# Prologue and drain rescheduling on the Scalar and Vector engines: early activation-table use, earlier weight splitting and high parts, and a reordered last two steps

A Trainium2 kernel in raw Bass, reviewed for correctness before it was run.

## The reference

~~~python
import numpy as np
import jax
import jax.numpy as jnp
def _softmax(x, axis=-1):
    return jax.nn.softmax(x, axis=axis)
def _gelu(x):
    return jax.nn.gelu(x, approximate=True)
def _silu(x):
    return jax.nn.silu(x)
def _sigmoid(x):
    return jax.nn.sigmoid(x)
def _layernorm(x, axis=-1, eps=1e-05):
    m = jnp.mean(x, axis=axis, keepdims=True)
    v = jnp.var(x, axis=axis, keepdims=True)
    return (x - m) / jnp.sqrt(v + eps)
def _scatter_add(tgt, idx, src, axis=0):
    return tgt.at[idx].add(src)
def _segment_sum(src, seg, n):
    return jax.ops.segment_sum(src, seg, n)
kernel_name = 'mk_seq_preln_d1_jaxref_r8_3473b1'
def setup_inputs(seed: int=0):
    np.random.seed(seed)
    _w = jnp.asarray
    def _L0_attn_setup():
        import jax, jax.numpy as jnp
        import numpy as np
        EPS = 1e-12
        HEADS = 16
        DIM_KEYS = 16
        DIM_VALUES = 64
        def l2norm(t):
            n = jnp.linalg.norm(t, axis=-1, keepdims=True)
            return t / jnp.maximum(n, EPS)
        def tanh_norm(t):
            n = jnp.linalg.norm(t, axis=-1, keepdims=True)
            return jnp.tanh(n) * (t / jnp.maximum(n, EPS))
        def split_heads(x, h):
            b, n, hd = x.shape
            return x.reshape(b, n, h, hd // h).transpose(0, 2, 1, 3)
        key = jax.random.key(seed)
        k1, k2, k3, k4 = jax.random.split(key, 4)
        b, n, dim = (4, 256, 128)
        dim_inner = (DIM_KEYS + DIM_VALUES) * HEADS
        tokens = jax.random.normal(k1, (b, n, dim), dtype=jnp.float32)
        Wqg = jax.random.normal(k2, (dim, dim_inner), dtype=jnp.float32) * dim ** (-0.5)
        Wkv = jax.random.normal(k3, (dim, dim_inner), dtype=jnp.float32) * dim ** (-0.5)
        Wout = jax.random.normal(k4, (DIM_VALUES * HEADS, dim), dtype=jnp.float32) * (DIM_VALUES * HEADS) ** (-0.5)
        return {'tokens': tokens, 'Wqg': Wqg, 'Wkv': Wkv, 'Wout': Wout}
    _L0_attn_in = _L0_attn_setup()
    def _L0_ffn_setup():
        import jax, jax.numpy as jnp
        import numpy as np
        H = 128
        M = 64
        E = 16
        TOP_K = 4
        N_GROUP = 4
        TOPK_GROUP = 2
        SCALE = 2.5
        B, S = (2, 128)
        def _gate(x2d, gate_kernel, gate_bias):
            n = x2d.shape[0]
            logits = jnp.dot(x2d.astype(jnp.float32), gate_kernel.astype(jnp.float32))
            scores = jax.nn.sigmoid(logits)
            scores_for_choice = scores + gate_bias
            group_scores = scores_for_choice.reshape(n, N_GROUP, E // N_GROUP)
            top2 = jax.lax.top_k(group_scores, k=2)[0]
            group_sum = jnp.sum(top2, axis=-1)
            group_idx = jax.lax.top_k(group_sum, k=TOPK_GROUP)[1]
            group_mask = jnp.zeros_like(group_sum).at[jnp.arange(n)[:, None], group_idx].set(1.0)
            score_mask = jnp.repeat(group_mask[:, :, None], E // N_GROUP, axis=2).reshape(n, E)
            masked_scores = jnp.where(score_mask > 0, scores_for_choice, 0.0)
            topk_weight, topk_idx = jax.lax.top_k(masked_scores, k=TOP_K)
            topk_weight = topk_weight / (jnp.sum(topk_weight, axis=-1, keepdims=True) + 1e-20)
            topk_weight = topk_weight * SCALE
            return (topk_idx, topk_weight)
        key = jax.random.key(seed)
        ks = jax.random.split(key, 9)
        sc_h = 1.0 / np.sqrt(H)
        sc_m = 1.0 / np.sqrt(M)
        return {'hidden_states': jax.random.normal(ks[0], (B, S, H), jnp.float32), 'gate_kernel': jax.random.normal(ks[1], (H, E), jnp.float32) * sc_h, 'gate_bias': jax.random.normal(ks[2], (E,), jnp.float32) * 0.01, 'w_gate': jax.random.normal(ks[3], (E, H, M), jnp.float32) * sc_h, 'w_up': jax.random.normal(ks[4], (E, H, M), jnp.float32) * sc_h, 'w_down': jax.random.normal(ks[5], (E, M, H), jnp.float32) * sc_m, 'sw_gate': jax.random.normal(ks[6], (H, 2 * M), jnp.float32) * sc_h, 'sw_up': jax.random.normal(ks[7], (H, 2 * M), jnp.float32) * sc_h, 'sw_down': jax.random.normal(ks[8], (2 * M, H), jnp.float32) * (1.0 / np.sqrt(2 * M))}
    _L0_ffn_in = _L0_ffn_setup()
    _d = {'L0_attn_tokens': _L0_attn_in['tokens'], 'L0_attn_Wqg': _L0_attn_in['Wqg'], 'L0_attn_Wkv': _L0_attn_in['Wkv'], 'L0_attn_Wout': _L0_attn_in['Wout'], 'L0_ffn_gate_kernel': _L0_ffn_in['gate_kernel'], 'L0_ffn_gate_bias': _L0_ffn_in['gate_bias'], 'L0_ffn_w_gate': _L0_ffn_in['w_gate'], 'L0_ffn_w_up': _L0_ffn_in['w_up'], 'L0_ffn_w_down': _L0_ffn_in['w_down'], 'L0_ffn_sw_gate': _L0_ffn_in['sw_gate'], 'L0_ffn_sw_up': _L0_ffn_in['sw_up'], 'L0_ffn_sw_down': _L0_ffn_in['sw_down']}
    _x0 = _d['L0_attn_tokens']
    _d['L0_attn_tokens'] = jax.random.normal(jax.random.fold_in(jax.random.key(seed), 1), (16, 256, 128), dtype=_x0.dtype)
    del _x0
    return _d
def reference(L0_attn_tokens, L0_attn_Wqg, L0_attn_Wkv, L0_attn_Wout, L0_ffn_gate_kernel, L0_ffn_gate_bias, L0_ffn_w_gate, L0_ffn_w_up, L0_ffn_w_down, L0_ffn_sw_gate, L0_ffn_sw_up, L0_ffn_sw_down):
    def _L0_attn_ref(tokens, Wqg, Wkv, Wout):
        import jax, jax.numpy as jnp
        import numpy as np
        EPS = 1e-12
        HEADS = 16
        DIM_KEYS = 16
        DIM_VALUES = 64
        def l2norm(t):
            n = jnp.linalg.norm(t, axis=-1, keepdims=True)
            return t / jnp.maximum(n, EPS)
        def tanh_norm(t):
            n = jnp.linalg.norm(t, axis=-1, keepdims=True)
            return jnp.tanh(n) * (t / jnp.maximum(n, EPS))
        def split_heads(x, h):
            b, n, hd = x.shape
            return x.reshape(b, n, h, hd // h).transpose(0, 2, 1, 3)
        qg = split_heads(tokens @ Wqg, HEADS)
        kv = split_heads(tokens @ Wkv, HEADS)
        queries, gates = (qg[..., :DIM_KEYS], qg[..., DIM_KEYS:])
        keys, values = (kv[..., :DIM_KEYS], kv[..., DIM_KEYS:])
        queries, keys, values = (l2norm(queries), l2norm(keys), l2norm(values))
        sim = jnp.einsum('bhid,bhjd->bhij', queries, keys)
        attn = jnp.square(jax.nn.relu(sim))
        aggr = jnp.einsum('bhij,bhjd->bhid', attn, values)
        out = tanh_norm(aggr) * jnp.tanh(jax.nn.silu(gates))
        b, h, n, d = out.shape
        out = out.transpose(0, 2, 1, 3).reshape(b, n, h * d)
        return out @ Wout
    def _L0_ffn_ref(hidden_states, gate_kernel, gate_bias, w_gate, w_up, w_down, sw_gate, sw_up, sw_down):
        import jax, jax.numpy as jnp
        import numpy as np
        H = 128
        M = 64
        E = 16
        TOP_K = 4
        N_GROUP = 4
        TOPK_GROUP = 2
        SCALE = 2.5
        B, S = (2, 128)
        def _gate(x2d, gate_kernel, gate_bias):
            n = x2d.shape[0]
            logits = jnp.dot(x2d.astype(jnp.float32), gate_kernel.astype(jnp.float32))
            scores = jax.nn.sigmoid(logits)
            scores_for_choice = scores + gate_bias
            group_scores = scores_for_choice.reshape(n, N_GROUP, E // N_GROUP)
            top2 = jax.lax.top_k(group_scores, k=2)[0]
            group_sum = jnp.sum(top2, axis=-1)
            group_idx = jax.lax.top_k(group_sum, k=TOPK_GROUP)[1]
            group_mask = jnp.zeros_like(group_sum).at[jnp.arange(n)[:, None], group_idx].set(1.0)
            score_mask = jnp.repeat(group_mask[:, :, None], E // N_GROUP, axis=2).reshape(n, E)
            masked_scores = jnp.where(score_mask > 0, scores_for_choice, 0.0)
            topk_weight, topk_idx = jax.lax.top_k(masked_scores, k=TOP_K)
            topk_weight = topk_weight / (jnp.sum(topk_weight, axis=-1, keepdims=True) + 1e-20)
            topk_weight = topk_weight * SCALE
            return (topk_idx, topk_weight)
        orig_shape = hidden_states.shape
        x = hidden_states.reshape(-1, orig_shape[-1])
        topk_idx, topk_weight = _gate(x, gate_kernel, gate_bias)
        onehot = (topk_idx[:, :, None] == jnp.arange(E)[None, None, :]).astype(topk_weight.dtype)
        combine = jnp.einsum('nke,nk->ne', onehot, topk_weight)
        g = jnp.einsum('nh,ehm->enm', x, w_gate)
        u = jnp.einsum('nh,ehm->enm', x, w_up)
        inter = jax.nn.silu(g) * u
        y_e = jnp.einsum('enm,emh->enh', inter, w_down)
        y = jnp.einsum('ne,enh->nh', combine, y_e)
        shared = jnp.dot(jax.nn.silu(jnp.dot(x, sw_gate)) * jnp.dot(x, sw_up), sw_down)
        return (y + shared).reshape(orig_shape)
    x = L0_attn_tokens
    x = x + _L0_attn_ref(_layernorm(x, axis=-1), L0_attn_Wqg, L0_attn_Wkv, L0_attn_Wout)
    x = x + _L0_ffn_ref(_layernorm(x, axis=-1), L0_ffn_gate_kernel, L0_ffn_gate_bias, L0_ffn_w_gate, L0_ffn_w_up, L0_ffn_w_down, L0_ffn_sw_gate, L0_ffn_sw_up, L0_ffn_sw_down)
    return x
_drawn_inputs = setup_inputs
def setup_inputs(seed=0):
    import zlib
    import numpy as np
    out = dict(_drawn_inputs(seed))
    spreads = {}
    factors = {}
    for name, (base, spread) in spreads.items():
        noise = np.random.default_rng([zlib.crc32(name.encode()), seed]).standard_normal(out[name].shape)
        drawn = base * np.exp(spread * noise) if base else spread * noise
        out[name] = jnp.asarray(drawn.astype(out[name].dtype))
    for name, factor in factors.items():
        out[name] = (out[name] * factor).astype(out[name].dtype)
    return out
~~~

## The kernel before

This version passed the check below.

Parts that the change does not touch are left out, as marked.

~~~python
from contextlib import ExitStack
import concourse.bass as bass
from concourse import mybir
F32 = mybir.dt.float32
F32R = mybir.dt.float32r
I32 = mybir.dt.int32
ALU = mybir.AluOpType
ACT = mybir.ActivationFunctionType
AX = mybir.AxisListType
P = 128
EPS_LN = 1e-5
TINY = 1e-35
INV_EPS = 1e12
RSQRT_MAGIC = 1597463007.0
SCALE = 2.5
REPLACED = -3.0e38
SENTINEL = -2.0e38
def kernel_body(nc, tokens, Wqg, Wkv, Wout, gate_kernel, gate_bias,
                               w_gate, w_up, w_down, sw_gate, sw_up, sw_down, out):
    B, N, D = tokens.shape
    E, _, M = w_gate.shape
    T = N // P
    DV = 64
    H = Wout.shape[0] // DV
    DK = Wqg.shape[1] // H - DV
    NP = H // 2
    EC = E // 2
    FC = EC + 1
    NG = 4
    EG = E // NG
    TOP_K = 4
    HK = H * DK
    HV = H * DV
    SLOTS = NP
    assert D == P and T == 2 and DK == 16 and 2 * M == P and 2 * DV == P and H == E == 16 and FC == 9
    SKIP = ("-", "skip", 0)
    FILL = [
# ... lines 38 to 48 left out
    ORDER = [job for slot in FILL for job in slot]
    assert len(FILL) == SLOTS and len(ORDER) % 4 == 0
    OFFSET = {"L": 2, "P": 1, "A": 0, "O": -1, "F": -2}
    JOBS = {"xT": 1, "qk": 2, "v": 4, "g": 4, "tr": NP, "ones": 1, "nT": 1, "rT": 1, "rB": 4, "y": 2,
# ... lines 53 to 55 left out
    ALL = set(OFFSET)
    FIRST_STEP, LOOP_FROM, LOOP_TO, LAST_STEP = -2, 4, B - 2, B + 1
    assert all(stages(s) == ALL for s in range(LOOP_FROM - 1, LOOP_TO)) and (LOOP_TO - LOOP_FROM) % 2 == 0
    with ExitStack() as ctx:
        def sb(name, shape, dt=F32):
            return ctx.enter_context(nc.sbuf_tensor(name, shape, dt))
        def sem(name):
            return ctx.enter_context(nc.semaphore(name))
# ... lines 64 to 77 left out
        RAW = 2 * (HK + HV) + 2 * FC * P
# ... lines 79 to 110 left out
        NS = T * S3
# ... lines 112 to 123 left out
        EB = E + 8
# ... lines 125 to 130 left out
        ps_s = [ctx.enter_context(nc.psum_tensor(f"ps_s{k}", [P, 512], F32)) for k in range(2)]
        ps_a = [ctx.enter_context(nc.psum_tensor(f"ps_a{k}", [P, 512], F32)) for k in range(2)]
        ps_f = [ctx.enter_context(nc.psum_tensor(f"ps_f{k}", [P, 512], F32)) for k in range(4)]
# ... lines 134 to 156 left out
        def run_steps(eng, step):
# ... lines 158 to 162 left out
            for s in range(LOOP_TO, LAST_STEP + 1):
                step(s, s % 2, stages(s), s)
        def wait(eng, semaphore, value):
            if not isinstance(value, int) or value > 0:
                eng.wait_ge(semaphore, value)
        def at_most(value, most):
            return min(value, most) if isinstance(value, int) else value
        def broadcast(ap, shape, at):
            return ap.unsqueeze(at).broadcast_to(shape)
        def squares_at(j):
# ... lines 173 to 182 left out
        def _(sp):
# ... lines 184 to 200 left out
            sp.dma_start(bias[:], gate_bias.rearrange("(a e) -> a e", a=1).broadcast_to([P, E])).then_inc(c_loaded, 16)
            def step(s, q, on, at):
                if "L" in on and "A" in on:
                    sp.wait_ge(x_kept, s + 1)
                    sp.wait_ge(ln1_ready, s + 1)
                    load_x(s + 2, q)
                if "F" in on:
                    sp.wait_ge(read["y2"], (s - 1) * 2)
                    sp.dma_start(out[s - 2].rearrange("(t p) d -> p t d", p=P), o_sb[:])\
                      .then_inc(out_stored, 16)
            run_steps(sp, step)
            sp.wait_ge(out_stored, 16 * B)
        @block.gpsimd
        def _(pool):
            n = [0]
            def built(ins):
                n[0] += 1
                ins.then_inc(consts_pool, 1)
                pool.wait_ge(consts_pool, n[0])
            built(pool.memset(ident[:], 0.0))
            built(pool.affine_select(out=ident[:], in_=ident[:], compare_op=ALU.not_equal, fill=1.0, base=0,
# ... lines 222 to 229 left out
            built(pool.affine_select(out=view, in_=view, compare_op=ALU.not_equal, fill=1.0, base=0,
                                     pattern=[[-2, 2], [-32, 4], [-1, 2]], channel_multiplier=1))
            def step(s, q, on, at):
                for k in range(SLOTS):
                    if "A" in on:
                        for h in (2 * k, 2 * k + 1):
                            wait(pool, values_done, 8 * s + (h - 4) // 2 + 1)
                            pool.wait_ge(relu_done, 16 * s + h + 1)
                            pool.tensor_tensor(p[h % 4][:], r[h % 2][:], r[h % 2][:], ALU.mult).then_inc(probs_done, 1)
                    if "P" in on:
                        b = s + 1
                        if k in (2, 3):
                            t = k - 2
                            wait(pool, done["tr"], 8 * b)
                            for part in range(2):
                                pool.wait_ge(qk_hi, 4 * b + 2 * t + part + 1)
# ... lines 246 to 257 left out
        def _(pe):
            pe.wait_ge(consts_pool, 7)
            pe.wait_ge(consts_dve, 2)
            weights = {"qk": 2, "v": 3, "g": 4, "gu": 6, "lg": 7, "y": 7, "y2": 7}
            def three(dst, stat, mov):
                pe.matmul(dst, stat[0], mov[0], start=True, stop=False)
                pe.matmul(dst, stat[0], mov[1], start=False, stop=False)
                return pe.matmul(dst, stat[1], mov[0], start=False, stop=True)
            def filler(stage, kind, j, s, q, at):
                b = s + OFFSET[stage]
                ps = bank[(kind, j)]
                pb = 1 - q
                if at is not None and kind in weights:
                    pe.wait_ge(w_lo, weights[kind])
                tok = [slice(t * P, (t + 1) * P) for t in range(T)]
                if kind == "xT":
# ... lines 274 to 322 left out
                elif kind == "x2T":
                    pe.wait_ge(ln2_ready, b + 1)
                    for t in range(T):
                        last = pe.transpose(ps[:, tok[t]], xn2[:, t, :], ident[:])
                elif kind == "lg":
                    pe.wait_ge(x2h_ready, b + 1)
                    pe.wait_ge(read["x2T"], b + 1)
                    for t in range(T):
                        pe.matmul(ps[:, t * E:(t + 1) * E], x2h[:, tok[t]].bitcast(F32), wroute[:], start=True, stop=False)
                        last = pe.matmul(ps[:, t * E:(t + 1) * E], x2l[:, tok[t]].bitcast(F32), wroute[:],
                                         start=False, stop=True)
                elif kind == "gu":
                    cols = slice(j * P, (j + 1) * P)
                    three(ps[:, 0:N], (weg[0][:, cols], weg[1][:, cols]), (x2h[:], x2l[:]))
                    last = three(ps[:, N:2 * N], (weu[0][:, cols], weu[1][:, cols]), (x2h[:], x2l[:]))
                else:
                    pe.wait_ge(read["cB"], 4 * b + 4)
                    for c in range(FC):
                        last = pe.matmul(ps[:, 0:D], it[:, c, tok[j]], wdown[:, c, :],
                                         start=(c == 0), stop=(c == FC - 1))
                last.then_inc(done[kind], 1)
            def wait_for_bank(n, s, at):
                m, d = n - 4, 0
                while True:
                    if m < 0:
                        m, d = m + len(ORDER), d - 1
                    stage, kind, j = ORDER[m]
                    if stage in (ALL if at is None else stages(at + d)):
                        break
                    if at is not None and at + d < FIRST_STEP:
                        return
                    m -= 4
                wait(pe, read[kind], (s + d + OFFSET[stage]) * JOBS[kind] + j + 1)
            def step(s, q, on, at):
                n = 0
                for k in range(SLOTS):
                    if "A" in on:
                        if k == 0:
                            pe.wait_ge(read["tr"], 8 * s + 8)
                        for t in range(T):
                            for e in range(2):
                                if t == 0:
                                    wait(pe, relu_done, 16 * s + 2 * k + e - 1)
                                rows = slice(64 * e, 64 * e + 64)
                                last = pe.matmul(ps_s[e][:, t * N:(t + 1) * N],
                                                 qkt[q][rows, k, N + t * P:N + (t + 1) * P], qkt[q][rows, k, 0:N],
                                                 start=True, stop=True)
                                if t == T - 1:
                                    last.then_inc(scores_done, 1)
                    for stage, kind, j in FILL[k]:
                        if stage in on:
                            wait_for_bank(n, s, at)
                            filler(stage, kind, j, s, q, at)
                        n += 1
                    if "A" in on:
                        wait(pe, aw_done, 8 * s + k - 1)
                        if k == 0:
                            pe.wait_ge(v_normed, 4 * s + 4)
                        for t in range(T):
                            for e in range(2):
                                h = 2 * k + e
                                if t == 0:
                                    pe.wait_ge(probs_done, 16 * s + h + 1)
                                last = pe.matmul(ps_a[k % 2][64 * e:64 * e + 64, 0:N],
                                                 v[q][:, t, h * DV:(h + 1) * DV], p[h % 4][:, t * N:(t + 1) * N],
                                                 start=(t == 0), stop=(t == T - 1))
                        last.then_inc(values_done, 1)
            run_steps(pe, step)
        @block.scalar
        def _(act):
            act.wait_ge(w_loaded[0], 32)
            gq = big[:, 0:HK + HV].rearrange("p (h c) -> p h c", h=H)
            kv = big[:, HK + HV:2 * (HK + HV)].rearrange("p (h c) -> p h c", h=H)
            base = 2 * (HK + HV)
            def heads(w, c):
                return w.rearrange("p (h c) -> p h c", c=c)
            act.activation(heads(wqk[0][:, 0:HK], DK), gq[:, :, 0:DK], ACT.Copy).then_inc(w_hi, 1)
            act.activation(heads(wqk[0][:, HK:2 * HK], DK), kv[:, :, 0:DK], ACT.Copy).then_inc(w_hi, 1)
            act.activation(heads(wv[0][:], DV), kv[:, :, DK:], ACT.Copy).then_inc(w_hi, 1)
            act.activation(heads(wg[0][:], DV), gq[:, :, DK:], ACT.Copy).then_inc(w_hi, 1)
            act.wait_ge(consts_dve, 2)
            def expert_weights():
                act.wait_ge(w_loaded[1], 32)
                act.activation(weg[0][:], big[:, base:base + FC * P], ACT.Copy).then_inc(w_hi, 1)
                act.wait_ge(w_loaded[2], 32)
                act.activation(weu[0][:], big[:, base + FC * P:base + 2 * FC * P], ACT.Copy).then_inc(w_hi, 1)
            def high_parts(t, s):
                b = s + 1
                wait(act, done["tr"], 8 * b)
                act.wait_ge(read["qk"], 2 * b + t + 1)
                for part in range(2):
                    hi, _, whole = slots_of(part, t)
                    act.activation(hi, whole, ACT.Copy).then_inc(qk_hi, 1)
            def gates(j, s, q):
                b = s + 1
                dst = wt[1 - q][:, 2 * j:2 * j + 2, :]
                act.wait_ge(read["g"], 4 * b + j + 1)
                act.activation(dst, dst, ACT.Tanh).then_inc(gate_ready, 1)
            def evacuate(stage, kind, j, s, q):
                b = s + OFFSET[stage]
                pq = 1 - q
                ps = bank[(kind, j)]
                count = b * JOBS[kind] + j + 1
                if kind == "xT":
                    wait(act, done["g"], 4 * b)
                    act.wait_ge(done[kind], count)
                    act.activation(xh[:], ps[:, 0:N], ACT.Copy).then_inc(xh_ready, 1)
                elif kind == "qk":
                    wait(act, qk_lo, 4 * b)
                    act.wait_ge(done[kind], count)
                    act.activation(qk[:, j, :], ps[:, 0:2 * HK], ACT.Copy).then_inc(read[kind], 1)
                elif kind == "v":
                    if j == 0:
                        wait(act, values_done, 8 * (b - 1))
                    act.wait_ge(done[kind], count)
                    act.activation(v[pq][:, j // 2, (j % 2) * 512:(j % 2 + 1) * 512], ps[:], ACT.Copy)
                    wait(act, sums_done, 6 * b + j)
                    act.activation(squares_at(j + 2), ps[:], ACT.Square).then_inc(read[kind], 1)
                elif kind == "g":
                    if j == 0:
                        wait(act, aw_done, 8 * (b - 1))
                    act.wait_ge(done[kind], count)
                    dst = wt[pq][:, 2 * j:2 * j + 2, :]
                    act.activation(dst, ps[:].rearrange("p (c n) -> p c n", n=N), ACT.Silu).then_inc(read[kind], 1)
                elif kind == "tr":
                    if j == 0:
                        wait(act, scores_done, 16 * (b - 1))
                    act.wait_ge(done[kind], count)
                    act.activation(qkt[pq][:, j, :], ps[:], ACT.Copy).then_inc(read[kind], 1)
                elif kind == "ones":
                    wait(act, read["y2"], 2 * (b - 1))
                    act.wait_ge(done[kind], count)
                    act.activation(n2row[pq], ps[:, 0:N], ACT.Copy).then_inc(read[kind], 1)
                elif kind in ("rT", "cT"):
                    if kind == "rT":
                        wait(act, done["cB"], 4 * (b - 1))
                    else:
                        act.wait_ge(done["rB"], at_most(4 * (b + 2), 4 * B))
                    act.wait_ge(done[kind], count)
                    act.activation(rt[:], ps[0:2 * H, 0:N], ACT.Copy).then_inc(read[kind], 1)
                elif kind == "x2T":
                    wait(act, done["gu"], FC * b)
                    act.wait_ge(done[kind], count)
                    act.activation(x2h[:], ps[:, 0:N], ACT.Copy).then_inc(x2h_ready, 1)
                elif kind == "lg":
                    act.wait_ge(done[kind], count)
                    act.activation(th[:], ps[:, 0:T * E], ACT.Tanh, scale=0.5).then_inc(read[kind], 1)
                elif kind == "gu":
                    wait(act, read["gu"], FC * b + j - 1)
                    act.wait_ge(done[kind], count)
                    act.activation(sg[j % 2][:], ps[:, 0:N], ACT.Silu).then_inc(silu_done, 1)
            def step(s, q, on, at):
                for k in range(SLOTS):
                    if "A" in on:
                        for h in (2 * k, 2 * k + 1):
                            wait(act, probs_done, 16 * s + h - 1)
                            act.wait_ge(scores_done, 16 * s + h + 1)
                            act.activation(r[h % 2][:], ps_s[h % 2][:], ACT.Relu).then_inc(relu_done, 1)
                    if ("A" in on and k > 0) or ("O" in on and k == 0):
                        pair, b = (k - 1, s) if k > 0 else (NP - 1, s - 1)
                        if pair == 0:
                            wait(act, done["ones"], s)
                            if at == 0:
                                act.wait_ge(w_lo, 6)
                        act.wait_ge(values_done, 8 * b + pair + 1)
                        act.activation(a2[:, pair, :], ps_a[pair % 2][:, 0:N], ACT.Square).then_inc(a2_done, 1)
                    if k == 3 and "O" in on:
                        act.wait_ge(n_ready, s)
                        act.activation(nn[:], nn[:], ACT.Tanh).then_inc(tanh_n, 1)
                    for stage, kind, j in FILL[k]:
                        if stage in on:
                            evacuate(stage, kind, j, s, q)
                        if (kind, j) in (("gu", 2), ("gu", 5)) and "P" in on:
                            high_parts(j // 3, s)
                    for stage, kind, j in FILL[k - 1] if k > 0 else ():
                        if kind == "g" and stage in on:
                            gates(j, s, q)
                if at == -1:
                    expert_weights()
            run_steps(act, step)
        @block.vector
        def _(dve):
            class Chain:
                def __init__(self, semaphore, per, b):
                    self.semaphore, self.per, self.b, self.n = semaphore, per, b, 0
                def __call__(self, ins, apart=False):
                    self.n += 1
                    assert self.n <= self.per
                    ins.then_inc(self.semaphore, 1)
                    dve.wait_ge(self.semaphore, self.b * self.per + self.n)
                    if apart:
                        dve.memset(carrier[:], 0.0)
                def end(self):
                    assert self.n == self.per, self.n
            def seed(link, tiles):
                m, y = tiles["m"][:], tiles["y"][:]
                link(dve.tensor_single_scalar(y.bitcast(I32), m.bitcast(I32), 1, ALU.logical_shift_right))
                link(dve.tensor_scalar(y.bitcast(I32), y.bitcast(I32), -1.0, RSQRT_MAGIC, ALU.mult, ALU.add))
            def newton(link, tiles):
                m, y, t = tiles["m"][:], tiles["y"][:], tiles["t"][:]
                link(dve.tensor_tensor(t, y, y, ALU.mult))
                link(dve.scalar_tensor_tensor(out=t, in0=t, scalar=-0.5, in1=m, op0=ALU.mult, op1=ALU.mult))
                link(dve.scalar_tensor_tensor(out=y, in0=t, scalar=1.5, in1=y, op0=ALU.add, op1=ALU.mult))
            RS_OPS = 11
            LN_OPS, NORM_OPS, P_OPS, O_OPS, F_OPS = RS_OPS, RS_OPS + 1, 2, 4, 21
            def row_stats(link, x, st, mv, part):
# ... lines 529 to 533 left out
                link(last)
                link(dve.tensor_scalar(ln["m"][:, part * T:part * T + T], mv[:, :, 1], EPS_LN, None, ALU.add))
            def normed_rows(x, mv, part, dst, ready):
                for t in range(T):
# ... lines 538 to 541 left out
            def built(ins):
                n[0] += 1
                ins.then_inc(consts_dve, 1)
                dve.wait_ge(consts_dve, n[0])
            dve.wait_ge(consts_pool, 7)
            dve.tensor_copy(sel[:], selraw)
            dve.memset(ones32[:], 0.0)
# ... lines 549 to 561 left out
            def rest(k, w, raw, c):
                dve.wait_ge(w_hi, k)
                lo, hi = w[1], w[0]
                if c:
                    lo, hi = lo.rearrange("p (h c) -> p h c", c=c), hi.rearrange("p (h c) -> p h c", c=c)
                dve.tensor_tensor(lo, raw, hi.bitcast(F32), ALU.subtract).then_inc(w_lo, 1)
            def projection_weights():
                rest(1, [w[:, 0:HK] for w in wqk], gq[:, :, 0:DK], DK)
                rest(2, [w[:, HK:2 * HK] for w in wqk], kv[:, :, 0:DK], DK)
                rest(3, [w[:] for w in wv], kv[:, :, DK:], DV)
                rest(4, [w[:] for w in wg], gq[:, :, DK:], DV)
            def expert_weights():
                rest(5, [w[:] for w in weg], big[:, base:base + FC * P], 0)
                rest(6, [w[:] for w in weu], big[:, base + FC * P:base + 2 * FC * P], 0)
                dve.wait_ge(c_loaded, 80)
                dve.tensor_copy(th[:, 0:E], bias[:]).then_inc(w_lo, 1)
            def squares(b):
                for j in range(2):
                    dve.wait_ge(read["qk"], 2 * b + j + 1)
                    dve.tensor_tensor(squares_at(j), qk[:, j, :], qk[:, j, :], ALU.mult)\
                       .then_inc(squares_done, 1)
            def sums(j, b):
# ... lines 584 to 590 left out
                dve.tensor_reduce(dst, squares_at(j).rearrange("p (h d) -> p h d", d=d),
                                  AX.X, ALU.add).then_inc(sums_done, 1)
            def norms_start(link, P_on, O_on, s):
                if P_on:
# ... lines 595 to 605 left out
            def value_scales(link, b, c):
                link(dve.tensor_scalar(rn3, rn3, INV_EPS, None, ALU.min))
                dve.tensor_tensor(c[:], rn3[:, :, 0:H], rn3[:, :, 0:H], ALU.mult)
                link(dve.tensor_tensor(rk2[:], rn3[:, :, H:2 * H], rn3[:, :, H:2 * H], ALU.mult))
                wait(dve, v_normed, 4 * b)
                dve.tensor_tensor(vs[:], rn3[:, :, 2 * H:S3], rk2[:], ALU.mult).then_inc(vs_ready, 1)
            def head_scales(link, b):
# ... lines 613 to 615 left out
            def split(link, dst, src, ready):
                link(dve.tensor_copy(split_hi[:], src))
                dve.tensor_copy(dst[:, :, 0, :], split_hi[:].bitcast(F32))
                dve.tensor_tensor(dst[:, :, 1, :], src, split_hi[:].bitcast(F32), ALU.subtract).then_inc(ready, 1)
            def route_scores(link, b):
                dve.wait_ge(read["lg"], b + 1)
                link(dve.tensor_scalar(sc[:], th[:], 0.5, 0.5, ALU.mult, ALU.add))
                link(dve.tensor_tensor(sc[:].rearrange("p (t e) -> p t e", t=T), sc[:].rearrange("p (t e) -> p t e", t=T),
                                       broadcast(bias[:], [P, T, E], 1), ALU.add))
                s4 = sc[:].rearrange("p (g e) -> p g e", e=EG)
                dve.tensor_tensor(pairs[:, :, 0:3], s4[:, :, 0:3], s4[:, :, 1:4], ALU.add)
                dve.tensor_tensor(pairs[:, :, 3:5], s4[:, :, 0:2], s4[:, :, 2:4], ALU.add)
                link(dve.tensor_tensor(pairs[:, :, 5:6], s4[:, :, 0:1], s4[:, :, 3:4], ALU.add))
                link(dve.tensor_reduce(gsum[:], pairs[:], AX.X, ALU.max))
            def route_groups(link):
                s4 = sc[:].rearrange("p (g e) -> p g e", e=EG)
                gs = gsum[:].rearrange("p (t g) -> p t g", t=T)
# ... lines 633 to 635 left out
                link(dve.tensor_tensor(eq[:], eq[:], broadcast(lower[:], [P, T, NG, NG], 1), ALU.mult))
                link(dve.tensor_tensor(gt[:], gt[:], eq[:], ALU.add))
                link(dve.tensor_reduce(rank[:].rearrange("p (t g) -> p t g", t=T), gt[:], AX.X, ALU.add))
                link(dve.tensor_scalar(rank[:], rank[:], 2.0, None, ALU.is_lt))
                link(dve.tensor_tensor(masked[:], s4, broadcast(rank[:], [P, T * NG, EG], 2), ALU.mult))
                link(dve.tensor_scalar(cand[:, :, 0:E], masked[:].rearrange("p (t g) e -> p t (g e)", t=T), 0.0, None,
                                       ALU.add))
            def route_experts(link, b):
                dve.memset(carrier[:], 0.0)
                for t in range(T):
# ... lines 646 to 652 left out
                link(dve.tensor_tensor(chosen[:], chosen[:], cand[:, :, 0:E], ALU.mult))
                link(dve.tensor_reduce(den[:], chosen[:], AX.X, ALU.add))
                link(dve.tensor_scalar(den[:], den[:], 1e-20, None, ALU.add))
                link(dve.reciprocal(den[:], den[:]))
                link(dve.scalar_tensor_tensor(out=comb[:], in0=chosen[:], scalar=SCALE,
                                              in1=broadcast(den[:], [P, T, E], 2), op0=ALU.mult, op1=ALU.mult))
                split(link, cs, comb[:], c_ready)
            def step(s, q, on, at):
                pq = 1 - q
                O, F = "O" in on, "F" in on
                b, fb = s - 1, s - 2
                if O:
                    link_o = Chain(ch_o, O_OPS, b)
                if F:
                    link_f = Chain(ch_f, F_OPS, fb)
                def gate_up(cs):
                    for c in cs:
                        dve.wait_ge(silu_done, FC * fb + c + 1)
                        if c == 0:
                            wait(dve, done["y2"], 2 * fb)
                        dve.tensor_tensor(it[:, c, :], bank[("gu", c)][:, N:2 * N], sg[c % 2][:], ALU.mult)\
                           .then_inc(read["gu"], 1)
                def scale_heads(js):
                    for j in js:
                        dve.wait_ge(done["rB"], 4 * b + j + 1)
                        dve.wait_ge(aw_done, 8 * b + 8)
                        part = aw[pq][:, 2 * j:2 * j + 2, :]
                        dve.tensor_tensor(part, bank[("rB", j)][:].rearrange("p (c n) -> p c n", n=N), part, ALU.mult)\
                           .then_inc(read["rB"], 1)
                def scale_hidden(js):
                    for j in js:
                        if j == 0:
                            dve.wait_ge(read["gu"], FC * fb + FC)
                        dve.wait_ge(done["cB"], 4 * fb + j + 1)
                        part = it[:, 2 * j:2 * j + 2, :]
                        dve.tensor_tensor(part, bank[("cB", j)][:].rearrange("p (c n) -> p c n", n=N), part,
                                          ALU.mult).then_inc(read["cB"], 1)
                L_on, P_on = "L" in on, "P" in on
                if L_on:
                    link_l = Chain(ch_l, 3, s + 2)
                if P_on:
                    link_p = Chain(ch_p, P_OPS, s + 1)
                if O:
                    link_n = Chain(ch_n, 3, b)
                if P_on or O:
                    link_norms = Chain(ch_norms, NORM_OPS, s + 1)
                if L_on or O:
                    link_ln = Chain(ch_ln, LN_OPS, s + 2)
                def gated_heads(k):
                    if ("A" in on and k > 0) or (O and k == 0):
                        pair, ab, ap = (k - 1, s, q) if k > 0 else (NP - 1, b, pq)
                        dve.wait_ge(a2_done, 8 * ab + pair + 1)
                        dve.wait_ge(gate_ready, 4 * ab + pair // 2 + 1)
                        if pair == 0:
                            wait(dve, done["y"], 2 * (s - 1))
                        dve.tensor_tensor(aw[ap][:, pair, :], ps_a[pair % 2][:, 0:N], wt[ap][:, pair, :], ALU.mult)\
                           .then_inc(aw_done, 1)
                for k in range(SLOTS):
                    if k == 0:
                        gated_heads(k)
                        if P_on:
                            squares(s + 1)
                            for j in range(4):
                                sums(j, s + 1)
                        if F:
                            route_scores(link_f, fb)
                    if k == 1:
                        if P_on:
                            sums(4, s + 1)
                        if F:
                            gate_up([0])
                        gated_heads(k)
                        if P_on:
                            sums(5, s + 1)
                        if O:
                            dve.wait_ge(done["nT"], b + 1)
                            dve.tensor_copy(n2, bank[("nT", 0)][:, 0:T * H]).then_inc(read["nT"], 1)
                        if P_on or O:
                            norms_start(link_norms, P_on, O, s)
                        if F:
                            gate_up([1, 2])
                    if k == 2:
                        for c in range(3):
                            if P_on or O:
                                newton(link_norms, nt)
                            if F:
                                gate_up([3 + c])
                            if c == 0:
                                gated_heads(k)
                        if O:
                            head_norms(link_o, b, rq2[pq])
                        if F:
                            gate_up([6, 7])
                    if k == 3:
                        if P_on:
                            value_scales(link_p, s + 1, rq2[pq])
                            link_p.end()
                        if O:
                            head_scales(link_o, b)
                            link_o.end()
                        if F:
                            gate_up([8])
                        gated_heads(k)
                        if F:
                            route_groups(link_f)
                    if k == 4:
                        if O:
                            scale_heads([0, 1, 2, 3])
                        gated_heads(k)
                        if L_on:
                            dve.wait_ge(x_loaded[q], (s + 2 - q) * 8 + 16)
                            row_stats(link_l, x_in[q], st1, mv1, 0)
                            link_l.end()
                        if F:
                            route_experts(link_f, fb)
                            link_f.end()
                    if k == 5:
                        gated_heads(k)
                    if k == 6:
                        if O:
                            dve.wait_ge(x_kept, b + 1)
                            for t in range(T):
                                dve.wait_ge(done["y"], 2 * b + t + 1)
                                dve.tensor_tensor(x1[pq][:, t, :], bank[("y", t)][:, 0:D], x_res[pq][:, t, :], ALU.add)\
                                   .then_inc(read["y"], 1)
                            dve.wait_ge(read["y"], 2 * b + 2)
                            row_stats(link_n, x1[pq], st2, mv2, 1)
                            link_n.end()
                        if F:
                            scale_hidden([0])
                        if L_on or O:
                            seed(link_ln, ln)
                        if F:
                            scale_hidden([1])
                        if L_on or O:
                            newton(link_ln, ln)
                        if F:
                            scale_hidden([2])
                        if L_on or O:
                            newton(link_ln, ln)
                        if F:
                            scale_hidden([3])
                        if L_on or O:
                            newton(link_ln, ln)
                            link_ln.end()
                        gated_heads(k)
                    if k == 7:
                        if O:
                            wait(dve, done["x2T"], b)
                            normed_rows(x1[pq], mv2, 1, xn2, ln2_ready)
                        if L_on:
                            wait(dve, done["xT"], s + 2)
                            normed_rows(x_in[q], mv1, 0, xn, ln1_ready)
                        gated_heads(k)
                        if at == FIRST_STEP:
                            projection_weights()
                        if P_on:
                            wait(dve, read["y"], 2 * s)
                            dve.wait_ge(x_loaded[pq], (s + 1 - pq) * 8 + 16)
                            dve.tensor_copy(x_res[pq][:], x_in[pq][:]).then_inc(x_kept, 1)
                        if O:
                            dve.wait_ge(x2h_ready, b + 1)
                            dve.tensor_tensor(x2l[:], bank[("x2T", 0)][:, 0:N], x2h[:].bitcast(F32), ALU.subtract)\
                               .then_inc(read["x2T"], 1)
                        if L_on:
                            dve.wait_ge(xh_ready, s + 3)
                            dve.tensor_tensor(xl[:], bank[("xT", 0)][:, 0:N], xh[:].bitcast(F32), ALU.subtract)\
                               .then_inc(read["xT"], 1)
                        if at == -1:
                            expert_weights()
                            dve.wait_ge(w_lo, 7)
                        if F:
                            wait(dve, out_stored, 16 * fb)
                            for t in range(T):
                                dve.wait_ge(done["y2"], 2 * fb + t + 1)
                                dve.tensor_tensor(o_sb[:, t, :], bank[("y2", t)][:, 0:D], x1[q][:, t, :], ALU.add)\
                                   .then_inc(read["y2"], 1)
            run_steps(dve, step)
_INS = ["L0_attn_tokens", "L0_attn_Wqg", "L0_attn_Wkv", "L0_attn_Wout", "L0_ffn_gate_kernel", "L0_ffn_gate_bias",
        "L0_ffn_w_gate", "L0_ffn_w_up", "L0_ffn_w_down", "L0_ffn_sw_gate", "L0_ffn_sw_up", "L0_ffn_sw_down"]
def kernel(**inputs):
    import numpy as np
    import concourse.bacc as bacc
    from concourse.bass_utils import run_bass_kernel_spmd
    nc = bacc.Bacc("TRN2", target_bir_lowering=False, num_devices=1)
    arrays, args = {}, []
    for name in _INS:
        a = np.ascontiguousarray(inputs[name])
        arrays[f"in_{name}"] = a
        args.append(nc.dram_tensor(f"in_{name}", a.shape, mybir.dt.from_np(a.dtype), kind="ExternalInput").ap())
    shape = inputs["L0_attn_tokens"].shape
    args.append(nc.dram_tensor("out_0", shape, F32, kind="ExternalOutput").ap())
    kernel_body(nc, *args)
    result = run_bass_kernel_spmd(nc, [arrays], core_ids=[0])
    return result.results[0]["out_0"]
~~~

## The change

The change shortens the ends of the software pipeline and leaves its steady state alone. The Scalar engine issues a tiny Tanh before the weights arrive, so that a table load overlaps the DMA. In step -1 it makes the query/key high parts directly after each evacuation and splits the expert weights after slot 3. On the Vector engine, step B runs the head scaling before the group routing. The last step, where only stage F is left, becomes a compact sequence with routing interleaved among the gate/up products.

~~~diff
--- before.py
+++ after.py
@@ -389,8 +389,10 @@
                         last.then_inc(values_done, 1)
             run_steps(pe, step)
         @block.scalar
         def _(act):
+            act.wait_ge(consts_pool, 2)
+            act.activation(sg[0][0:1, 0:1], ident[0:1, 0:1], ACT.Tanh)
             act.wait_ge(w_loaded[0], 32)
             gq = big[:, 0:HK + HV].rearrange("p (h c) -> p h c", h=H)
             kv = big[:, HK + HV:2 * (HK + HV)].rearrange("p (h c) -> p h c", h=H)
             base = 2 * (HK + HV)
@@ -491,15 +493,18 @@
                         act.activation(nn[:], nn[:], ACT.Tanh).then_inc(tanh_n, 1)
                     for stage, kind, j in FILL[k]:
                         if stage in on:
                             evacuate(stage, kind, j, s, q)
-                        if (kind, j) in (("gu", 2), ("gu", 5)) and "P" in on:
+                        if at == -1:
+                            if kind == "qk":
+                                high_parts(j, s)
+                        elif (kind, j) in (("gu", 2), ("gu", 5)) and "P" in on:
                             high_parts(j // 3, s)
                     for stage, kind, j in FILL[k - 1] if k > 0 else ():
                         if kind == "g" and stage in on:
                             gates(j, s, q)
-                if at == -1:
-                    expert_weights()
+                    if at == -1 and k == 3:
+                        expert_weights()
             run_steps(act, step)
         @block.vector
         def _(dve):
             class Chain:
@@ -686,8 +691,14 @@
                         dve.wait_ge(done["cB"], 4 * fb + j + 1)
                         part = it[:, 2 * j:2 * j + 2, :]
                         dve.tensor_tensor(part, bank[("cB", j)][:].rearrange("p (c n) -> p c n", n=N), part,
                                           ALU.mult).then_inc(read["cB"], 1)
+                def output_rows():
+                    wait(dve, out_stored, 16 * fb)
+                    for t in range(T):
+                        dve.wait_ge(done["y2"], 2 * fb + t + 1)
+                        dve.tensor_tensor(o_sb[:, t, :], bank[("y2", t)][:, 0:D], x1[q][:, t, :], ALU.add)\
+                           .then_inc(read["y2"], 1)
                 L_on, P_on = "L" in on, "P" in on
                 if L_on:
                     link_l = Chain(ch_l, 3, s + 2)
                 if P_on:
@@ -706,8 +717,19 @@
                         if pair == 0:
                             wait(dve, done["y"], 2 * (s - 1))
                         dve.tensor_tensor(aw[ap][:, pair, :], ps_a[pair % 2][:, 0:N], wt[ap][:, pair, :], ALU.mult)\
                            .then_inc(aw_done, 1)
+                if at == LAST_STEP:
+                    route_scores(link_f, fb)
+                    gate_up([0, 1])
+                    route_groups(link_f)
+                    gate_up([2, 3, 4, 5])
+                    route_experts(link_f, fb)
+                    link_f.end()
+                    gate_up([6, 7, 8])
+                    scale_hidden([0, 1, 2, 3])
+                    output_rows()
+                    return
                 for k in range(SLOTS):
                     if k == 0:
                         gated_heads(k)
                         if P_on:
@@ -752,18 +774,23 @@
                             link_o.end()
                         if F:
                             gate_up([8])
                         gated_heads(k)
-                        if F:
+                        if F and at != B:
                             route_groups(link_f)
+                        if at == -1:
+                            expert_weights()
+                            dve.wait_ge(w_lo, 7)
                     if k == 4:
                         if O:
                             scale_heads([0, 1, 2, 3])
                         gated_heads(k)
                         if L_on:
                             dve.wait_ge(x_loaded[q], (s + 2 - q) * 8 + 16)
                             row_stats(link_l, x_in[q], st1, mv1, 0)
                             link_l.end()
+                        if F and at == B:
+                            route_groups(link_f)
                         if F:
                             route_experts(link_f, fb)
                             link_f.end()
                     if k == 5:
@@ -817,17 +844,10 @@
                         if L_on:
                             dve.wait_ge(xh_ready, s + 3)
                             dve.tensor_tensor(xl[:], bank[("xT", 0)][:, 0:N], xh[:].bitcast(F32), ALU.subtract)\
                                .then_inc(read["xT"], 1)
-                        if at == -1:
-                            expert_weights()
-                            dve.wait_ge(w_lo, 7)
-                        if F:
-                            wait(dve, out_stored, 16 * fb)
-                            for t in range(T):
-                                dve.wait_ge(done["y2"], 2 * fb + t + 1)
-                                dve.tensor_tensor(o_sb[:, t, :], bank[("y2", t)][:, 0:D], x1[q][:, t, :], ALU.add)\
-                                   .then_inc(read["y2"], 1)
+                        if F:
+                            output_rows()
             run_steps(dve, step)
 _INS = ["L0_attn_tokens", "L0_attn_Wqg", "L0_attn_Wkv", "L0_attn_Wout", "L0_ffn_gate_kernel", "L0_ffn_gate_bias",
         "L0_ffn_w_gate", "L0_ffn_w_up", "L0_ffn_w_down", "L0_ffn_sw_gate", "L0_ffn_sw_up", "L0_ffn_sw_down"]
 def kernel(**inputs):
~~~

## The check

The check is the build for the chip, then a run in the instruction-level simulator with its race detector on. The run must end, and the outputs must be finite and agree with the reference within bounds. The ways it can end:

A. it passes
B. a data race: two accesses to the same memory (SBUF, PSUM or DRAM) that nothing orders, a PSUM bank conflict among them
C. a semaphore race: a wait that different increments can meet, or an increment or clear that is not ordered with a wait and can change what the wait sees
D. deadlock or hang: instructions wait on each other for ever, whether the build finds the cycle, the simulator stops, or the run times out
E. NaN or inf turns up in an output or on the way
F. wrong values: finite, but they differ from the reference by more than the check allows
G. a read of memory that was never written or still holds another tile's data, or an access out of bounds
H. the build refuses the kernel: no space, an operand or instruction that the hardware rules do not allow, or a check of the builder such as low-precision accumulation
I. the chip stops the program with an error

## The review, before the run

With B = 16, steps run from -2 to 17. Offsets give step -1 = {L, P}, step 16 = {O, F} and step 17 = {F}. The new conditions test `at`. Inside the dynamic loop they fall through to the old path, provided `at` is not one of these constants there, as the existing `at is None` tests imply.

**Warm-up activation.**
- It reads `ident[0:1, 0:1]` after `act.wait_ge(consts_pool, 2)`. The first two `built` calls on Pool are the memset and the affine_select of `ident`, and Pool waits after each. Only that second increment can satisfy the wait, and the value read is finite.
- It writes `sg[0][0:1, 0:1]`. The next writer is the Silu of `gu` 0 in step 2, on the same engine. Long before that, ACT waits on its own later increments, for example `read["qk"]` in `high_parts`.
- Vector reads `sg` only after `silu_done`.
- The remaining doubt is whether an omitted line uses `sg` as scratch for `selraw`. `sg` is indexed as its own pair of tiles, so this is unlikely.
- The Trainium skill's "ScalarE: Activation LUTs" says a switch of table set costs time, so this affects timing and not values.

**High parts in step -1.**
- Each `qk` job is evacuated and then `high_parts(j, s)` runs. `b` is 0, so the `done["tr"]` wait vanishes, and `read["qk"] >= j + 1` is met by the activation just issued.
- Two jobs times two parts give four `qk_hi` increments in the same order. Pool asks for 1 to 4 in slots 2 and 3. The `elif` stops the `gu` positions from adding four more.
- The copies now run earlier, but the buffers have no previous batch. `qk` is the raw projection, so no Vector norm result is needed first.

**Expert weights.**
- ACT raises `w_hi` to 5 and 6 at the end of its slot 3. Vector waits for them at the end of its own slot 3, after `value_scales` has raised `vs_ready`.
- ACT slots 0 to 3 need `sums_done` of at most 3, PE results, and possibly `qk_lo` for transposes. Vector issues all six `sums` in slots 0 and 1, and Pool needs only `qk_hi`. The visible waits close no cycle.
- `xT` needs `ln1_ready` from Vector slot 7, after these waits, so its evacuation must lie past ACT slot 3. The unchanged Vector code orders it that way.
- `w_lo` still runs 5, 6, 7, and `c_loaded` at 80 depends only on DMAs. The guard `act.wait_ge(w_lo, 6)` before the first `a2` write is still present, and the raw weights are now read earlier, which is the safe direction.

**Step 16.** `route_groups` moves behind `scale_heads`. Nothing outside Vector waits for its results, and `route_experts` still follows. The `ch_f` links keep their order and count.

**Step 17.**
- The branch contains everything F did: scores, groups, experts, `gate_up` 0 to 8 in ascending order, four `scale_hidden` jobs and two output rows. So `read["gu"]` gains 9, `read["cB"]` 4, `read["y2"]` 2 and `c_ready` 1, as before, and `link_f.end()` still checks 21.
- ACT's Silu of job j waits for `read["gu"]` at 9·15 + j - 1, so it needs product j - 2. Routing between the groups waits only on `read["lg"]` and Vector's own chain.
- `c_ready` arrives earlier than before, so `cT` cannot be starved. The old `cs` reader finished in step 16, because `scale_hidden` there waited for `done["cB"]`.
- PSUM reuse still goes through `wait_for_bank` on the same `read` counts.
- `scale_hidden(0)` waits for all nine products, and `y2` waits for `read["cB"]`.

**Same-engine hazards.** The skill's "VectorE: DVE Perf Modes" says program order alone does not protect a read after write. `gsum`, `cand` and `den` each end in `link`, which waits on the producer, so inserting `gate_up` between routing phases removes no needed wait.

**`output_rows`.** It keeps `x1[q]`, the `out_stored` wait and `fb`, and `return` skips no other stage at step 17.

**Numerics and shapes.** Operands and arithmetic are unchanged. The only new operation is a [1, 1] Tanh.

The place that deserves the least trust is the step -1 handshake through `w_hi` in slot 3, together with unseen aliases of `sg` and `big`.

A 91%, B 3%, C 1%, D 3%, E 0.5%, F 0.5%, G 0.5%, H 0.4%, I 0.1%.

Forecast: A

## The result

The version passed the check.

## An earlier try

An earlier version of this change failed with a data race:

~~~text
RaceCondition: Single-core race (core 0)
WRITE(ident) without proper synchronization with prior op READ(ident) which is Activation instruction #1, but this WRITE is only synchronized with Activation instructions through #0.
Prior Instruction I-4230 : ACT Activation wait:S[consts_pool]>=1 out=[dt.float32@sg0_set:[[256, 1], [1, 1]]] in=[dt.float32@ident_set:[[128, 1], [1, 1]], 0, 1, 0] func=ActivationFunctionType.Tanh 
Current Instruction I-143 :  PL TensorScalarAffineSelect out=[dt.float32@ident_set:[[128, 128], [1, 128]]] in=[R[Pool_val_1065353216_144], dt.float32@ident_set:[[128, 128], [1, 128]]] base=0 pattern=[[-1, 128]] channel_multiplier=1 compare_op=AluOpType.not_equal fill_value=nan  update:S[consts_pool]++1
~~~

From that version to this one:

~~~diff
--- before.py
+++ after.py
@@ -384,19 +384,19 @@
                                 if t == 0:
                                     pe.wait_ge(probs_done, 16 * s + h + 1)
                                 last = pe.matmul(ps_a[k % 2][64 * e:64 * e + 64, 0:N],
                                                  v[q][:, t, h * DV:(h + 1) * DV], p[h % 4][:, t * N:(t + 1) * N],
                                                  start=(t == 0), stop=(t == T - 1))
                         last.then_inc(values_done, 1)
             run_steps(pe, step)
         @block.scalar
         def _(act):
-            act.wait_ge(consts_pool, 1)
+            act.wait_ge(consts_pool, 2)
             act.activation(sg[0][0:1, 0:1], ident[0:1, 0:1], ACT.Tanh)
             act.wait_ge(w_loaded[0], 32)
             gq = big[:, 0:HK + HV].rearrange("p (h c) -> p h c", h=H)
             kv = big[:, HK + HV:2 * (HK + HV)].rearrange("p (h c) -> p h c", h=H)
             base = 2 * (HK + HV)
             def heads(w, c):
                 return w.rearrange("p (h c) -> p h c", c=c)
             act.activation(heads(wqk[0][:, 0:HK], DK), gq[:, :, 0:DK], ACT.Copy).then_inc(w_hi, 1)
             act.activation(heads(wqk[0][:, HK:2 * HK], DK), kv[:, :, 0:DK], ACT.Copy).then_inc(w_hi, 1)
~~~

## Which parts matter

Each of these was run through the same check:

- the change without its part at lines 393 to 393 (from `act.wait_ge(w_loaded[0], 32)`) of the kernel before: passed the check
- the change without its part at lines 766 to 829 (from `if F:`) of the kernel before: was refused by the build ("AssertionError: 14 /   line 855, in _: run_steps(dve, step) /   line 164, in run_steps: step(s, s % 2, stages(s), s)")

## Why

The change moves work on Scalar and Vector at both ends of the pipeline. With B = 16 and the printed `OFFSET`, step -1 holds L and P, step 16 holds O and F, and step 17 holds F alone.

**Warm-up Tanh.** It reads `ident[0:1, 0:1]`, which Pool writes twice: `memset` is the first `built` call and `affine_select`, in place, is the second. `act.wait_ge(consts_pool, 2)` puts the read after both. The earlier try waited for 1. The detector then reported "WRITE(ident) without proper synchronization with prior op READ(ident)", naming Pool's TensorScalarAffineSelect as the write. The memset had finished, but nothing held back the second write. The two tries differ only in that number. The run without the warm-up also passed, so no result depends on it.

**Chain counts.** `F_OPS` is 21, and `link_f.end()` asserts it for each step that runs F. `route_scores` makes 4 links. `if F and at != B` removes `route_groups` from slot 3 of step 16, and `if F and at == B` puts it back in slot 4. The run without the part at lines 766 to 829 lacks the second half (and the edits to Vector slot 7), and the build stopped with "AssertionError: 14". Since 21 - 14 = 7, that fits the loss of `route_groups`: six of its links are printed, and three of its lines are left out. The frame shown is the tail loop of `run_steps`, which covers step 16. Nothing outside Vector loses by the move, because `route_experts` already stood after `scale_heads`.

**High parts in step -1.** Two `qk` jobs times two parts give four `qk_hi` increments, the number Pool awaits with `4 * b + 2 * t + part + 1` at b = 0. `elif` keeps the `gu` positions from adding four more. A plain `if` would put the semaphore four ahead, and later Pool waits could pass before the data was ready (not run).

**Expert weights in step -1.** Vector waits for `w_hi` 5 and 6 at the end of its slot 3. Scalar raises them at the end of its own slot 3. A cycle would need Scalar, in slots 0 to 3, to wait for something Vector does later. The candidate is `xT`, whose input rows come from `normed_rows` in Vector slot 7.

The old code places `xT` by itself. In a step with A and L, Vector's `gated_heads(6)` needs the `a2` of pair 5. Scalar issues that at the start of slot 6, and it comes before `normed_rows`. PE's wait for those rows is among the lines left out; given it, the evacuation of `xT` must stand in `FILL` slot 6 or later, or the passing version would have hung. `sums_done` for `v` needs at most 3, and Vector issues all six sums in slots 0 and 1.

**Step 17.** The branch keeps `gate_up` 0 to 8 in ascending order, four `scale_hidden` jobs and two output rows, so `read["gu"]`, `read["cB"]` and `read["y2"]` rise by 9, 4 and 2 as before. Scalar's Silu j needs `9 * 15 + j - 1`, which is product j - 2. In the printed lines, routing waits only on `read["lg"]`, ahead of the first product, and on its own chain. `c_ready` now comes before products 6 to 8, so a wait on it is met earlier in Vector's order than before. Running `scale_hidden` ahead of `gate_up([6, 7, 8])` would hang Vector, because job 0 waits for all nine products (not run).

**Not settled.** The moves of the high parts and the expert weights, and the step 17 branch, were not left out singly. `FILL` and several buffer definitions are not printed, so the absence of harmful aliases of `sg` and `big` rests on the pass with the race detector on.

## On a chip

No run shown was on a chip, and none gives a time, so whether the early Tanh hides a table load behind the weight DMA stays open. "ScalarE: Activation LUTs" gives about 2.7 µs per switch to another set, and a wrong result without a fault if the needed set is not active; the back end normally places the load.

## The review in hindsight

The forecast was right. The step that decided the warm-up was "Only that second increment can satisfy the wait", reached by pairing the count with the memset and the affine_select of `ident`. The earlier try confirms it, since a wait for 1 raced with exactly that second write.

The count for step 17, "`link_f.end()` still checks 21", named the guard that later refused the build when half of the step 16 move was left out.

One link was stated and not worked out: `xT` "must lie past ACT slot 3. The unchanged Vector code orders it that way." The claim holds. The printed code and the pass of the version before support it through `gated_heads(6)` and the `a2` of pair 5, and the review could have quoted that in place of an assertion about an unprinted `FILL`.

The remaining doubt, aliases of `sg` and `big`, concerned lines that are left out, and a low chance was fair.

## What to carry to other kernels

When an engine starts reading a constant early, find the last write to it and check that the wait cannot be met before that write's increment; here a wait for the first write left the reader racing with the second. When work moves between slots under a condition, check that the two conditions are complements and that the total per step is unchanged. A counter asserted at the end of a chain, as `link_f.end()` is here, can turn a lost half of such a move into a build error, where the moved work is counted in that chain.
